# Message summation: re-dividing the building of the one-hot placement matrices between the Vector and Scalar engines

A Trainium2 kernel in raw Bass, reviewed for correctness before it was run.

## The reference

~~~python
import numpy as np
import jax
import jax.numpy as jnp
def _softmax(x, axis=-1):
    return jax.nn.softmax(x, axis=axis)
def _gelu(x):
    return jax.nn.gelu(x, approximate=True)
def _silu(x):
    return jax.nn.silu(x)
def _sigmoid(x):
    return jax.nn.sigmoid(x)
def _layernorm(x, axis=-1, eps=1e-05):
    m = jnp.mean(x, axis=axis, keepdims=True)
    v = jnp.var(x, axis=axis, keepdims=True)
    return (x - m) / jnp.sqrt(v + eps)
def _scatter_add(tgt, idx, src, axis=0):
    return tgt.at[idx].add(src)
def _segment_sum(src, seg, n):
    return jax.ops.segment_sum(src, seg, n)
kernel_name = 'mk_gnn_preln_d2_gnn_r8_076e07'
def setup_inputs(seed: int=0):
    np.random.seed(seed)
    _w = jnp.asarray
    def _rec_inputs():
        import jax
        import jax.numpy as jnp
        _gk = jax.random.key(seed)
        x = -0.0003713 + 1 * jax.random.normal(jax.random.fold_in(_gk, 1), (6250, 256), jnp.float32)
        src = jax.random.randint(jax.random.fold_in(_gk, 2), (100000,), 0, 6250, jnp.int32)
        dst = jnp.minimum((6250 * jax.random.uniform(jax.random.fold_in(_gk, 3), (100000,)) ** 2.0).astype(jnp.int32), 49999)
        _o = jnp.argsort(dst, stable=True)
        src = src[_o]
        dst = dst[_o]
        edge_type_6 = jax.random.randint(jax.random.fold_in(_gk, 13), (100000,), 0, 6, jnp.int32)
        node_type_3 = jax.random.randint(jax.random.fold_in(_gk, 14), (6250,), 0, 3, jnp.int32)
        return (x, src, dst, edge_type_6, node_type_3)
    x, src, dst, edge_type_6, node_type_3 = _rec_inputs()
    def _L0_gnn_setup():
        import jax, jax.numpy as jnp
        import numpy as np
        N, E, D, T, R, H = (6250, 50000, 256, 3, 6, 4)
        DK = D // H
        OUT = H * DK
        LN_EPS = 1e-05
        key = jax.random.key(seed)
        ks = jax.random.split(key, 16)
        std = 0.02
        f32 = jnp.float32
        inp = {'x': jax.random.normal(ks[0], (N, D), f32), 'Wk': jax.random.normal(ks[1], (T, D, OUT), f32) * std, 'bk': jnp.zeros((T, OUT), f32), 'Wq': jax.random.normal(ks[2], (T, D, OUT), f32) * std, 'bq': jnp.zeros((T, OUT), f32), 'Wv': jax.random.normal(ks[3], (T, D, OUT), f32) * std, 'bv': jnp.zeros((T, OUT), f32), 'Wa': jax.random.normal(ks[4], (T, OUT, OUT), f32) * std, 'ba': jnp.zeros((T, OUT), f32), 'rel_pri': jnp.ones((R, H), f32), 'rel_att': jax.random.normal(ks[5], (R, H, DK, DK), f32) * (1.0 / np.sqrt(DK)), 'rel_msg': jax.random.normal(ks[6], (R, H, DK, DK), f32) * (1.0 / np.sqrt(DK)), 'skip': jnp.ones((T,), f32), 'ln_g': jnp.ones((T, OUT), f32), 'ln_b': jnp.zeros((T, OUT), f32), 'node_type': jax.random.randint(ks[7], (N,), 0, T), 'edge_src': jax.random.randint(ks[8], (E,), 0, N), 'edge_dst': jax.random.randint(ks[9], (E,), 0, N), 'edge_type': jax.random.randint(ks[10], (E,), 0, R), 'n_heads': H}
        return inp
    _L0_gnn_all = _L0_gnn_setup()
    _L0_gnn_in = {k: v for k, v in _L0_gnn_all.items() if k in ('Wk', 'bk', 'Wq', 'bq', 'Wv', 'bv', 'Wa', 'ba', 'rel_pri', 'rel_att', 'rel_msg', 'skip', 'ln_g', 'ln_b')}
    del _L0_gnn_all
    def _L1_gnn_setup():
        import jax, jax.numpy as jnp
        import numpy as np
        N = 6250
        E = 100000
        IN = 256
        H = 4
        C = 64
        NEG_SLOPE = 0.2
        BN_EPS = 1e-05
        key = jax.random.key(seed)
        ks = jax.random.split(key, 6)
        feature = jax.random.normal(ks[0], (N, IN), jnp.float32)
        edge_index = jax.random.randint(ks[1], (2, E), 0, N, dtype=jnp.int64)
        W = jax.random.normal(ks[2], (IN, H * C), jnp.float32) * 0.05
        att_src = jax.random.normal(ks[3], (H, C), jnp.float32) * 0.1
        att_dst = jax.random.normal(ks[4], (H, C), jnp.float32) * 0.1
        bias = jnp.zeros((H * C,), jnp.float32)
        gamma = jnp.ones((H * C,), jnp.float32)
        beta = jnp.zeros((H * C,), jnp.float32)
        return {'feature': feature, 'edge_index': edge_index, 'W': W, 'att_src': att_src, 'att_dst': att_dst, 'bias': bias, 'gamma': gamma, 'beta': beta}
    _L1_gnn_all = _L1_gnn_setup()
    _L1_gnn_in = {k: v for k, v in _L1_gnn_all.items() if k in ('W', 'att_src', 'att_dst', 'bias', 'gamma', 'beta')}
    del _L1_gnn_all
    return {'x': x, 'src': src, 'dst': dst, 'edge_type_6': edge_type_6, 'node_type_3': node_type_3, 'L0_gnn_Wk': _L0_gnn_in['Wk'], 'L0_gnn_bk': _L0_gnn_in['bk'], 'L0_gnn_Wq': _L0_gnn_in['Wq'], 'L0_gnn_bq': _L0_gnn_in['bq'], 'L0_gnn_Wv': _L0_gnn_in['Wv'], 'L0_gnn_bv': _L0_gnn_in['bv'], 'L0_gnn_Wa': _L0_gnn_in['Wa'], 'L0_gnn_ba': _L0_gnn_in['ba'], 'L0_gnn_rel_pri': _L0_gnn_in['rel_pri'], 'L0_gnn_rel_att': _L0_gnn_in['rel_att'], 'L0_gnn_rel_msg': _L0_gnn_in['rel_msg'], 'L0_gnn_skip': _L0_gnn_in['skip'], 'L0_gnn_ln_g': _L0_gnn_in['ln_g'], 'L0_gnn_ln_b': _L0_gnn_in['ln_b'], 'L1_gnn_W': _L1_gnn_in['W'], 'L1_gnn_att_src': _L1_gnn_in['att_src'], 'L1_gnn_att_dst': _L1_gnn_in['att_dst'], 'L1_gnn_bias': _L1_gnn_in['bias'], 'L1_gnn_gamma': _L1_gnn_in['gamma'], 'L1_gnn_beta': _L1_gnn_in['beta']}
def reference(x, src, dst, edge_type_6, node_type_3, L0_gnn_Wk, L0_gnn_bk, L0_gnn_Wq, L0_gnn_bq, L0_gnn_Wv, L0_gnn_bv, L0_gnn_Wa, L0_gnn_ba, L0_gnn_rel_pri, L0_gnn_rel_att, L0_gnn_rel_msg, L0_gnn_skip, L0_gnn_ln_g, L0_gnn_ln_b, L1_gnn_W, L1_gnn_att_src, L1_gnn_att_dst, L1_gnn_bias, L1_gnn_gamma, L1_gnn_beta):
    import jax
    import jax.numpy as jnp
    def _L0_gnn_ref(x, Wk, bk, Wq, bq, Wv, bv, Wa, ba, rel_pri, rel_att, rel_msg, skip, ln_g, ln_b, node_type, edge_src, edge_dst, edge_type, n_heads):
        import jax, jax.numpy as jnp
        import numpy as np
        N, E, D, T, R, H = (6250, 50000, 256, 3, 6, 4)
        DK = D // H
        OUT = H * DK
        LN_EPS = 1e-05
        n, d = x.shape
        r, h = rel_pri.shape
        dk = rel_att.shape[-1]
        out_dim = h * dk
        ar = jnp.arange(n)
        def typed_linear(inp_, W, b):
            y = jnp.einsum('ni,tio->tno', inp_, W) + b[:, None, :]
            return y[node_type, ar]
        k = typed_linear(x, Wk, bk).reshape(n, h, dk)
        q = typed_linear(x, Wq, bq).reshape(n, h, dk)
        v = typed_linear(x, Wv, bv).reshape(n, h, dk)
        k_rel = jnp.einsum('nhd,rhde->rnhe', k, rel_att)
        v_rel = jnp.einsum('nhd,rhde->rnhe', v, rel_msg)
        key_e = k_rel[edge_type, edge_src]
        val_e = v_rel[edge_type, edge_src]
        att = (q[edge_dst] * key_e).sum(-1) * rel_pri[edge_type] / jnp.sqrt(jnp.float32(dk))
        seg = edge_dst * r + edge_type
        S = n * r
        amax = jax.ops.segment_max(att, seg, num_segments=S)
        amax = jax.lax.stop_gradient(jnp.where(jnp.isfinite(amax), amax, 0.0))
        ex = jnp.exp(att - amax[seg])
        denom = jax.ops.segment_sum(ex, seg, num_segments=S)
        w = ex / denom[seg]
        hsum = jax.ops.segment_sum(w[:, :, None] * val_e, seg, num_segments=S)
        cnt = jax.ops.segment_sum(jnp.ones((seg.shape[0],), x.dtype), seg, num_segments=S)
        t_rel = hsum.reshape(n, r, out_dim)
        present = cnt.reshape(n, r) > 0
        nrel = jnp.maximum(present.sum(-1), 1).astype(x.dtype)
        t = (t_rel * present[..., None].astype(x.dtype)).sum(1) / nrel[:, None]
        trans = typed_linear(t, Wa, ba)
        alpha = jax.nn.sigmoid(skip)[node_type][:, None]
        out = trans * alpha + x * (1.0 - alpha)
        mu = out.mean(-1, keepdims=True)
        var = out.var(-1, keepdims=True)
        normed = (out - mu) * jax.lax.rsqrt(var + LN_EPS) * ln_g[node_type] + ln_b[node_type]
        has_msg = present.any(-1)[:, None]
        return jnp.where(has_msg, normed, x)
    def _L1_gnn_ref(feature, edge_index, W, att_src, att_dst, bias, gamma, beta):
        import jax, jax.numpy as jnp
        import numpy as np
        N = 6250
        E = 100000
        IN = 256
        H = 4
        C = 64
        NEG_SLOPE = 0.2
        BN_EPS = 1e-05
        n = feature.shape[0]
        x = (feature @ W).reshape(n, H, C)
        a_src = jnp.einsum('nhc,hc->nh', x, att_src)
        a_dst = jnp.einsum('nhc,hc->nh', x, att_dst)
        loop = jnp.arange(n, dtype=edge_index.dtype)
        src = jnp.concatenate([edge_index[0], loop])
        dst = jnp.concatenate([edge_index[1], loop])
        e = jax.nn.leaky_relu(a_src[src] + a_dst[dst], NEG_SLOPE)
        m = jax.ops.segment_max(e, dst, num_segments=n)
        ex = jnp.exp(e - m[dst])
        denom = jax.ops.segment_sum(ex, dst, num_segments=n)
        alpha = ex / denom[dst]
        msg = x[src] * alpha[:, :, None]
        out = jax.ops.segment_sum(msg, dst, num_segments=n)
        h = out.reshape(n, H * C) + bias
        mu = jnp.mean(h, axis=0)
        var = jnp.var(h, axis=0)
        h = (h - mu) * jax.lax.rsqrt(var + BN_EPS) * gamma + beta
        h = jax.nn.elu(h)
        return feature + h
    edge_index = jnp.stack([src, dst])
    h = jnp.maximum(_layernorm(x, axis=-1), 0.0)
    x = x + _L0_gnn_ref(h, L0_gnn_Wk, L0_gnn_bk, L0_gnn_Wq, L0_gnn_bq, L0_gnn_Wv, L0_gnn_bv, L0_gnn_Wa, L0_gnn_ba, L0_gnn_rel_pri, L0_gnn_rel_att, L0_gnn_rel_msg, L0_gnn_skip, L0_gnn_ln_g, L0_gnn_ln_b, node_type_3, src, dst, edge_type_6, 4)
    h = jnp.maximum(_layernorm(x, axis=-1), 0.0)
    x = x + _L1_gnn_ref(h, edge_index, L1_gnn_W, L1_gnn_att_src, L1_gnn_att_dst, L1_gnn_bias, L1_gnn_gamma, L1_gnn_beta)
    return x
_drawn_inputs = setup_inputs
def setup_inputs(seed=0):
    import zlib
    import numpy as np
    out = dict(_drawn_inputs(seed))
    spreads = {'L0_gnn_bk': (0.0, 0.8),
     'L0_gnn_bq': (0.0, 0.8),
     'L0_gnn_bv': (0.0, 0.295),
     'L0_gnn_ba': (0.0, 0.1),
     'L0_gnn_rel_pri': (1.0, 0.6),
     'L0_gnn_skip': (1.0, 0.2),
     'L0_gnn_ln_g': (1.0, 0.2),
     'L0_gnn_ln_b': (0.0, 0.1),
     'L1_gnn_bias': (0.0, 0.8),
     'L1_gnn_gamma': (1.0, 0.2),
     'L1_gnn_beta': (0.0, 0.1)}
    factors = {'L0_gnn_Wk': 8.0, 'L0_gnn_Wq': 8.0, 'L0_gnn_rel_att': 8.0}
    for name, (base, spread) in spreads.items():
        noise = np.random.default_rng([zlib.crc32(name.encode()), seed]).standard_normal(out[name].shape)
        drawn = base * np.exp(spread * noise) if base else spread * noise
        out[name] = jnp.asarray(drawn.astype(out[name].dtype))
    for name, factor in factors.items():
        out[name] = (out[name] * factor).astype(out[name].dtype)
    return out
~~~

## The kernel before

This version passed the check below.

Parts that the change does not touch are left out, as marked.

~~~python
from contextlib import ExitStack
import concourse.bass as bass
from concourse import mybir
from concourse.alu_op_type import AluOpType as ALU
P = 128
N, D, H, DK, R, T = 6250, 256, 4, 64, 6, 3
E = 100000
NB = -(-N // P)
NP = NB * P
NLAST = N - (NB - 1) * P
SUP = 2 * P
NS = 392
EP = NS * SUP
PADDST = NP - 1
NV = NS + NB - 1
VT = 4
NT = NV // VT
NC = 2 * NV
LV = NV * SUP
GR = P // H
SL = LV // GR
CT = 8
CW = NC // CT
ROW1 = D + H
MSG = D + 2 * H
BIG = 1e30
SB = 51
PADS = 5
XG = 7
HROW = D + 4
HB = 6
EARLY = 24
EPS = 1e-5
SLOPE = 0.2
assert NV % VT == 0 and LV % GR == 0 and NC % CT == 0 and EP >= E + 1 and NS % 4 == 0
F32, BF16, I32, I16 = mybir.dt.float32, mybir.dt.bfloat16, mybir.dt.int32, mybir.dt.int16
ACT = mybir.ActivationFunctionType
AX = mybir.AxisListType
ds, ts = bass.ds, bass.ts
F_DST, F_KV, F_SRC, F_REL, F_FIRST, F_LAST, NF = 0, 1, 2, 3, 4, 5, 6
# ... lines 41 to 47 left out
class Stage(ExitStack):
# ... lines 49 to 51 left out
    def sem(self, name):
        self.sems.append(self.nc.alloc_semaphore(name))
# ... lines 54 to 60 left out
def scratch(nc):
    def d(name, shape, dt=F32):
        return nc.dram_tensor(name, shape, dt, kind="Internal").ap()
# ... lines 64 to 75 left out
def consts(nc, ctx, ntype, xs):
    def sb(name, shape, dt=F32):
        return ctx.enter_context(nc.sbuf_tensor(name, shape, dt))
    c = dict(ident=sb("ident", [P, P]), identb=sb("identb", [P, P], BF16), ones=sb("ones", [P, P]),
# ... lines 80 to 82 left out
             x_in=[nc.alloc_semaphore(f"x_in{g}") for g in range(XG)], t_in=nc.alloc_semaphore("type_in"))
    sem = nc.alloc_semaphore("const_done")
# ... lines 85 to 114 left out
def order_nodes(nc, ctx):
    def sb(name, shape, dt=F32):
        return ctx.enter_context(nc.sbuf_tensor(name, shape, dt))
    return dict(tm=sb("tm", [NB, T, P]), posi=sb("tposi", [P, NB], I32), padi=sb("tpadi", [P, PADS], I32), styp=sb("styp", [1, SB], I32))
def order_edges(nc, c, dr, src, dst, etype, o, x, xs):
    EQ, EC = 125, E // 125
    PC = E // 20
    G = 8
    fields = (("dst_o", dst), ("src_o", src), ("rel_o", etype))
    with Stage(nc) as tmp:
        def sb(name, shape, dt=F32):
            return tmp.enter_context(nc.sbuf_tensor(name, shape, dt))
        cur = sb("o_cur", [EQ, 3, EC], I32)
        flag = sb("o_flag", [1, 1], I32)
        with Stage(nc) as chk:
            nxt = chk.enter_context(nc.sbuf_tensor("o_next", [EQ, EC], I32))
            down = chk.enter_context(nc.sbuf_tensor("o_down", [EQ, EC], F32))
            total = chk.enter_context(nc.sbuf_tensor("o_total", [EQ, 1], F32))
            ps = chk.enter_context(nc.psum_tensor("o_ps", [P, 512], F32))
            s_z, s_in, s_cp, s_t, s_p, s_st = (chk.sem(n) for n in ("o_z", "o_in", "o_cp", "o_t", "o_p", "o_st"))
            s_type, s_place, s_iota = (chk.sem(n) for n in ("o_type", "o_place", "o_iota"))
            def small(name, shape):
                return chk.enter_context(nc.sbuf_tensor(name, shape, F32))
# ... lines 138 to 153 left out
            ps2 = chk.enter_context(nc.psum_tensor("o_ps2", [P, 512], F32))
            with nc.Block() as block:
# ... lines 156 to 180 left out
                def _(dve):
# ... lines 182 to 224 left out
                    dve.wait_ge(s_p, 1)
                    step(nc.vector.tensor_scalar(flag[:], ps[0:1, 0:1], 1.0, None, ALU.min))
                @block.tensor
                def _(pe):
# ... lines 229 to 238 left out
def rank_edges(nc, dr, dst, fields, cur, EQ, EC, PC, G, tmp):
    def sb(name, shape, dt=F32):
        return tmp.enter_context(nc.sbuf_tensor(name, shape, dt))
# ... lines 242 to 318 left out
def edge_tables(nc, ctx, o):
    def keep(name, shape, dt=F32):
        return ctx.enter_context(nc.sbuf_tensor(name, shape, dt))
# ... lines 322 to 325 left out
def prepare_edges(nc, v, c, dr, src, dst, etype, o, xs, mv, scale, shift, weights, given):
    tm = o["tm"]
    Q = NS // 4
    full, rest = divmod(E, SUP)
    tail = full - 3 * Q
    with Stage(nc) as tmp:
        def sb(name, shape, dt=F32):
            return tmp.enter_context(nc.sbuf_tensor(name, shape, dt))
# ... lines 334 to 365 left out
        psum = tmp.enter_context(nc.psum_tensor("ps_prep", [P, 4, 512], F32))
# ... lines 367 to 373 left out
        with nc.Block() as block:
            @block.gpsimd
            def _(pool):
# ... lines 377 to 400 left out
                for b in range(NB):
                    if b == EARLY:
                        records()
                    n = NLAST if b == NB - 1 else P
                    pool.wait_ge(h_set, b + 1)
                    nc.gpsimd.indirect_dma_start(out=dr["hsort"], out_offset=bass.IndirectOffsetOnAxis(ap=o["posi"][0:n, b:b + 1], axis=0),
# ... lines 407 to 443 left out
            def _(dve):
                step = Chain(dve, sem("prep_steps"))
                tt, tsc = nc.vector.tensor_tensor, nc.vector.tensor_scalar
                GX = NB // XG
# ... lines 448 to 453 left out
                for g in range(XG):
                    dve.wait_ge(c["x_in"][g], 32 if g == XG - 1 else 16)
                    for b in range(g * GX, (g + 1) * GX):
                        nc.vector.bn_stats(stats[:, b], xs[:, b]).then_inc(s_bn, 1)
# ... lines 458 to 480 left out
                dve.wait_ge(s_ps, 1)
                step(tsc(turn[0:NB - 1], psum[0:NB - 1, 0, 0:1], float(NS - 1), pplus[0:NB - 1, 0:1], ALU.min, ALU.add))
                tsc(cmp[0:NB - 1], viota[0:NB - 1], turn[0:NB - 1, 0:1], None, ALU.is_ge).then_inc(s_cmp, 1)
                dve.wait_ge(s_ps, 2)
# ... lines 485 to 538 left out
            def _(act):
                GX = NB // XG
# ... lines 541 to 581 left out
WEIGHTS = (("wkv", 2 * T * 2 * D), ("wq", 2 * T * D), ("rel", 2 * 2 * R * DK), ("pri", R * H))
EARLY_ROOM = sum(n for _, n in WEIGHTS)
def projection_weights(nc, early):
    w, at = dict(w_in=nc.alloc_semaphore("pj_w_in")), 0
# ... lines 586 to 603 left out
def project(nc, c, dr, v, qs, q_back, weights, a):
    K3 = 65
    W = 2 * D
    with Stage(nc) as tmp:
        def sb(name, shape, dt=F32):
            return tmp.enter_context(nc.sbuf_tensor(name, shape, dt))
# ... lines 610 to 624 left out
        psT = tmp.enter_context(nc.psum_tensor("psT", [P, 512], F32))
        psKV = tmp.enter_context(nc.psum_tensor("psKV", [P, 512], F32))
        psQ = tmp.enter_context(nc.psum_tensor("psQ", [P, 512], F32))
        psU = tmp.enter_context(nc.psum_tensor("psU", [P, 512], F32))
        psR = tmp.enter_context(nc.psum_tensor("psR", [P, 4, 512], F32))
# ... lines 630 to 637 left out
        LO, HI = 3, 47
        def blk(b):
            return 0 <= b < SB if isinstance(b, int) else True
        def later(b, n=1):
            return b >= n if isinstance(b, int) else True
        def sweep(engine, step):
            def place(n):
# ... lines 645 to 652 left out
        with nc.Block() as block:
# ... lines 654 to 720 left out
            def _(dve):
# ... lines 722 to 735 left out
                nc.vector.tensor_copy(bias[64:96], raw[64:96]).then_inc(ready, 1)
                def places(b, m, q):
                    dve.wait_ge(h_in[m], 16 * (q + 1))
                    if later(b, 4):
# ... lines 740 to 761 left out
                def step(at):
# ... lines 763 to 768 left out
                    if blk(at(2)[0]):
                        places(*at(2))
                places(0, 0, 0)
                sweep(dve, step)
            @block.tensor
            def _(pe):
# ... lines 775 to 783 left out
                def product(b, m, q):
                    if isinstance(b, int):
                        kind = pe.value_load(v["styp"][0:1, b:b + 1], min_val=0, max_val=T - 1)
                    else:
                        if m == LO % 4:
                            pe.load(regs, v["styp"][0:1, ds(b, 4)])
# ... lines 790 to 835 left out
GS = 4
SLOTS = 4 * GS
NI = NC // SLOTS
def edge_scores(nc, c, dr, v, layer, table, index, node, width, node_in, early):
    L = layer
    vcol = D if L == 0 else 0
    cols = D if L == 0 else 2 * H
    with Stage(nc) as tmp:
        def sb(name, shape, dt=F32):
            return tmp.enter_context(nc.sbuf_tensor(f"{name}{L}", shape, dt))
# ... lines 846 to 852 left out
        att = early[:, 0:H * NC].rearrange("p (h n) -> p h n", h=H)
        own = sb("own", [P, H, NC]) if L == 1 else None
        stage = early[0:CW, H * NC:H * NC + 2 * H * P].rearrange("c (n h p) -> c n h p", n=2, h=H)
        psB = tmp.enter_context(nc.psum_tensor(f"psB{L}", [P, 2, 512], F32))
        psD = tmp.enter_context(nc.psum_tensor(f"psD{L}", [P, 4, 512], F32))
        psX = tmp.enter_context(nc.psum_tensor(f"psX{L}", [P, 2, 512], F32))
        got = [sem(f"got{k}_") for k in range(SLOTS)]
        kept = [sem(f"kept{g}_") for g in range(SLOTS // GS)]
        used, bc_done, off_done, hot_done, dst_done, prod_done, sc_done, sc_kept = map(sem, (
            "used", "bc_done", "off_done", "hot_done", "dst_done", "prod_done", "sc_done", "sc_kept"))
        tr_done, tr_out = map(sem, ("atr_done", "atr_out"))
        wr = [sem("awr0_"), sem("awr1_")]
        NX = CT * (1 + (L == 1))
        with nc.Block() as block:
# ... lines 867 to 877 left out
            def _(sp):
# ... lines 879 to 886 left out
                for n in range(NX):
                    a = dr["att"] if n < CT else dr["self_"]
                    sp.wait_ge(tr_out, n + 1)
                    sp.dma_start(a.rearrange("h (t c p) -> t c h p", t=CT, p=P)[n % CT], stage[:, n % 2]).then_inc(wr[n % 2], 16)
# ... lines 891 to 895 left out
            def _(pe):
# ... lines 897 to 899 left out
                with pe.Fori(0, NI) as i:
# ... lines 901 to 908 left out
                    for t in range(SLOTS // 2):
                        if t + 1 < SLOTS // 2:
                            spread_places(t + 1)
                        pe.wait_ge(hot_done, i * (SLOTS // 2) + t + 1)
                        for j in range(2):
                            k = 2 * t + j
# ... lines 915 to 917 left out
                for n in range(NX):
                    a = att if n < CT else own
                    if n == 0:
                        pe.wait_ge(sc_kept, 2 * NI if L == 1 else NI)
                    if n >= 2:
                        pe.wait_ge(tr_out, n - 1)
# ... lines 924 to 927 left out
            def _(act):
                act.sem_inc(off_done, 2)
                with act.Fori(0, NI) as i:
                    for t in range(SLOTS // 2):
                        V = i * (SLOTS // 2) + t
# ... lines 933 to 935 left out
                        act.wait_ge(dst_done, 2 * V)
                        nc.scalar.activation(hot[:, t % 2], off[:, t % 2], ACT.Relu, bias=1.0, scale=-1.0).then_inc(hot_done, 1)
            @block.vector
            def _(dve):
# ... lines 940 to 942 left out
                with dve.Fori(0, NI) as i:
                    K = i * SLOTS
# ... lines 945 to 947 left out
                    for k in range(SLOTS):
                        dve.wait_ge(got[k], 16 * (i + 1))
                        dve.wait_ge(dst_done, K + k + 5)
                        if L == 0:
# ... lines 952 to 954 left out
                            if k:
                                reduce_(k - 1)
                        else:
                            nc.vector.tensor_tensor(sc[:, k], rows[:, k, D:D + H], psD[:, k % 4, 0:H], ALU.add).then_inc(sc_done, 1)
                            nc.vector.tensor_copy(own[:, :, ds(K + k, 1)].rearrange("p h o -> p (h o)"), psD[:, k % 4, H:2 * H]).then_inc(prod_done, 1)
                        if k % GS == GS - 1:
                            if L == 0:
                                dve.wait_ge(prod_done, K + k + 5)
                            else:
                                dve.wait_ge(sc_done, K + k + 5)
                            dve.sem_inc(used, GS)
# ... lines 966 to 982 left out
def softmax_by_relation(nc, c, dr):
    with Stage(nc) as tmp:
        def sb(name, shape, dt=F32):
            return tmp.enter_context(nc.sbuf_tensor(name, shape, dt))
# ... lines 987 to 997 left out
        psE = tmp.enter_context(nc.psum_tensor("s_psE", [P, 2, 512], F32))
        psB = tmp.enter_context(nc.psum_tensor("s_psB", [P, 2, 512], F32))
        psF = tmp.enter_context(nc.psum_tensor("s_psF", [P, 512], F32))
# ... lines 1001 to 1005 left out
        with nc.Block() as block:
# ... lines 1007 to 1016 left out
            def _(act):
                act.wait_ge(f_in, 16 * (H + 1))
                def masks(n):
                    r = n % R
                    if n:
                        act.wait_ge(placed, min(n, R))
                        act.wait_ge(same, n)
                    nc.scalar.activation(mk[:], rel[:], ACT.Abs, scale=-1.0, bias=c["iota"][:, r:r + 1]).then_inc(far, 1)
# ... lines 1025 to 1065 left out
            def _(dve):
# ... lines 1067 to 1071 left out
                step(tsc(la[:], la[:], -BIG, None, ALU.mult))
                step(scan(pf[:], fi[:], fi[:], 0.0, ALU.add, ALU.min))
                step(scan(sf[:][:, ::-1], la[:][:, ::-1], la[:][:, ::-1], 0.0, ALU.add, ALU.min))
                nc.vector.tensor_copy(edge[:, 0, 0:1], pf[:, SL - 1:SL]).then_inc(f_row, 1)
                nc.vector.tensor_copy(edge[:, 0, 1:2], sf[:, 0:1]).then_inc(f_row, 1)
                dve.wait_ge(f_turn, 1)
                step(nc.vector.tensor_copy(flag[:].rearrange("o k p -> o (k p)"), psF[0:1, 0:2 * P]))
                def forward(n):
                    b = n % 2
                    op0, op1, low = (ALU.add, ALU.max, -BIG) if n < R else (ALU.mult, ALU.add, 0.0)
                    if n < R:
                        dve.wait_ge(mask, n + 1)
                        tt(x[b][:], att[:], mk[:], ALU.add).then_inc(placed, 1)
                    else:
                        stt(out=x[b][:], in0=rel[:], scalar=float(n - R), in1=att[:], op0=ALU.is_equal, op1=ALU.mult).then_inc(placed, 1)
                    dve.wait_ge(placed, n + 1)
                    scan(x[b][:], fi[:], x[b][:], low, op0, op1).then_inc(fw_done, 1)
                    dve.wait_ge(fw_done, n + 1)
                def backward(n):
                    b = n % 2
                    op0, low = (ALU.add, -BIG) if n < R else (ALU.mult, 0.0)
                    if n >= 2:
                        dve.wait_ge(turned, n - 1)
# ... lines 1095 to 1099 left out
                def rows(n):
                    b = n % 2
                    op0, op1, low = (ALU.add, ALU.max, -BIG) if n < R else (ALU.mult, ALU.add, 0.0)
                    dve.wait_ge(turned, n + 1)
                    nc.vector.tensor_copy(row[:, b].rearrange("o k p -> o (k p)"), psE[0:1, b, 0:2 * P]).then_inc(taken, 1)
# ... lines 1105 to 1109 left out
                def total(n, ahead=None):
                    b = n % 2
                    op0, op1 = (ALU.add, ALU.max) if n < R else (ALU.mult, ALU.add)
                    dve.wait_ge(returned, n + 1)
                    nc.vector.tensor_copy(back[:, b], psB[:, b, 0:2]).then_inc(topped, 1)
# ... lines 1115 to 1121 left out
                    dve.wait_ge(same, n + 1)
                    dve.wait_ge(s_set, 1 if n < R else 2)
                    nc.vector.copy_predicated(sel[:], eq[b][:].bitcast(I16), x[b][:]).then_inc(used, 1)
                def pair(n):
# ... lines 1126 to 1140 left out
                step(nc.vector.memset(ran[:], 0.0))
                dve.wait_ge(s_ex, 1)
                for n in range(R, 2 * R, 2):
                    pair(n)
                dve.wait_ge(used, 2 * R)
                step(nc.vector.reciprocal(sel[:], sel[:]))
                tt(att[:], att[:], sel[:], ALU.mult).then_inc(s_w, 1)
def sum_messages(nc, c, dr, v, layer, weights, nh, acc):
    L = layer
    width = D + nh
    V8 = SLOTS // 2
    with Stage(nc) as tmp:
        def sb(name, shape, dt=F32):
            return tmp.enter_context(nc.sbuf_tensor(f"{name}{L}", shape, dt))
        def sem(name):
            return tmp.sem(f"{name}{L}")
        win = sb("win", [CW, 2, nh, P])
        w = sb("wgt", [P, NC, nh])
        rows = sb("vrows", [P, SLOTS, D])
        wv = sb("wv", [P, SLOTS, width])
        hot = sb("vhot", [P, SLOTS, P])
        far = sb("vfar", [P, GS, P])
        run = sb("run", [P, V8, MSG])
        psW = tmp.enter_context(nc.psum_tensor(f"psW{L}", [P, 2, 1024], F32))
        psM = tmp.enter_context(nc.psum_tensor(f"psM{L}", [P, 4, 512], F32))
        w_in = [sem("w_in0_"), sem("w_in1_")]
        loaded = [sem(f"loaded{g}_") for g in range(4)]
        wv_done = [sem("wv_even_"), sem("wv_odd_")]
        w_tr, w_out, ww_done, hot_done, far_done, last_hot, m_done, run_done, kept = map(sem, (
            "w_tr", "w_out", "ww_done", "vhot_done", "vfar_done", "vhot_last", "m_done", "run_done", "sum_kept"))
        NG = SLOTS // GS
        def weigh(engine, ops, i, g):
            engine.wait_ge(loaded[g], 16 * (i + 1))
            engine.wait_ge(m_done, i * V8 + 2 * g + 2)
            ops.tensor_tensor(
                wv[:, g * GS:(g + 1) * GS, 0:D].rearrange("p k (h d) -> p k h d", h=H),
                rows[:, g * GS:(g + 1) * GS].rearrange("p k (h d) -> p k h d", h=H),
                w[:, ts(i * NG + g, GS), 0:H].unsqueeze(3).to_broadcast([P, GS, H, DK]), ALU.mult).then_inc(wv_done[g % 2], 1)
        with nc.Block() as block:
            @block.sync
            def _(sp):
                for t in range(CT):
                    if t >= 2:
                        sp.wait_ge(w_tr, t - 1)
                    sp.dma_start(win[:, t % 2], weights.rearrange("h (t c p) -> t c h p", t=CT, p=P)[t]).then_inc(w_in[t % 2], 16)
                with sp.Fori(0, NI) as i:
                    for g in range(NG):
                        sp.wait_ge(wv_done[g % 2], i * (NG // 2) + g // 2 + 1)
                        o = dr["val"].rearrange("(i k p) d -> i p k d", k=GS, p=P)[ds(i * NG + g, 1)]
                        sp.dma_start(rows[:, g * GS:(g + 1) * GS], o.rearrange("o p k d -> (o p) k d")).then_inc(loaded[g], 16)
            @block.scalar
            def _(act):
                act.sem_inc(kept, V8)
                act.wait_ge(w_out, CT)
                def beside(i, g):
                    act.wait_ge(m_done, i * V8 + 2 * g + 2)
                    nc.scalar.copy(wv[:, g * GS:(g + 1) * GS, D:width], w[:, ts(i * NG + g, GS)]).then_inc(ww_done, 1)
                regs = [act.alloc_register(f"sblk{t}") for t in range(4)]
                def keep(i, visits):
                    if visits[0] % 4 == 0:
                        act.load(regs, v["blk"][0:1, ds(i * V8 + visits[0], 4)])
                    for t in visits:
                        V = i * V8 + t
                        blk = act.snap(regs[t % 4], min_val=0, max_val=NB - 1)
                        act.wait_ge(run_done, V + 5)
                        act.wait_ge(kept, V + V8)
                        nc.scalar.copy(acc[:, ds(blk, 1)].rearrange("p o d -> p (o d)"), run[:, t]).then_inc(kept, 1)
                def places(i):
                    g = NG - 1
                    for k in range(GS):
                        ins = nc.scalar.activation(far[:, k], c["iota"][:], ACT.Abs, scale=-1.0, bias=v["dr"][:, ds(i * SLOTS + (g * GS + k), 1)])
                    ins.then_inc(far_done, 1)
                    act.wait_ge(far_done, i + 1)
                    act.wait_ge(m_done, i * V8 + 2 * g + 2)
                    nc.scalar.activation(hot[:, g * GS:(g + 1) * GS], far[:], ACT.Relu, bias=1.0, scale=-1.0).then_inc(last_hot, 1)
                def turn(i, first=False):
                    for g in range(NG):
                        if g == 2:
                            places(i)
                        beside(i, g)
                        if g >= 2:
                            keep(i, (2 * g - 4, 2 * g - 3))
                        elif not first:
                            keep(i - 1, (2 * g + 4, 2 * g + 5))
                turn(0, True)
                with act.Fori(1, NI) as i:
                    turn(i)
                keep(NI - 1, range(4, V8))
            @block.gpsimd
            def _(pool):
                pool.sem_inc(wv_done[1], NG // 2)
                pool.wait_ge(w_out, CT)
                with pool.Fori(0, NI) as i:
                    for g in range(1, NG, 2):
                        pool.wait_ge(hot_done, i * (NG - 1) + min(g + 1, NG - 1))
                        weigh(pool, nc.gpsimd, i, g)
            @block.tensor
            def _(pe):
                pe.sem_inc(m_done, V8)
                for t in range(CT):
                    pe.wait_ge(w_in[t % 2], 16 * (t // 2 + 1))
                    if t >= 2:
                        pe.wait_ge(w_out, t - 1)
                    for h in range(nh):
                        ins = nc.tensor.transpose(psW[:, t % 2, h * P:h * P + CW], win[:, t % 2, h], c["ident"][0:CW, 0:CW])
                    ins.then_inc(w_tr, 1)
                with pe.Fori(0, NI) as i:
                    for t in range(V8):
                        if t % 2 == 0:
                            if t // 2 < NG - 1:
                                pe.wait_ge(hot_done, i * (NG - 1) + t // 2 + 1)
                            else:
                                pe.wait_ge(last_hot, i + 1)
                            pe.wait_ge(wv_done[t // 2 % 2], (i + 1) * (NG // 2) + t // 4 + 1)
                            pe.wait_ge(ww_done, i * NG + t // 2 + 1)
                        pe.wait_ge(run_done, i * V8 + t + 1)
                        for j in range(2):
                            ins = nc.tensor.matmul(psM[:, t % 4, 0:width], hot[:, 2 * t + j], wv[:, 2 * t + j], start=(j == 0), stop=(j == 1))
                        ins.then_inc(m_done, 1)
            @block.vector
            def _(dve):
                dve.sem_inc(wv_done[0], NG // 2)
                for t in range(CT):
                    dve.wait_ge(w_tr, t + 1)
                    nc.vector.tensor_copy(w[:, t * CW:(t + 1) * CW].rearrange("p c h -> p h c"),
                                          psW[:, t % 2].rearrange("p (h c) -> p h c", c=P)[:, 0:nh, 0:CW]).then_inc(w_out, 1)
                dve.sem_inc(run_done, 3)
                nc.vector.memset(run[:], 0.0).then_inc(run_done, 1)
                dve.wait_ge(w_out, CT)
                def add(i, t):
                    V = i * V8 + t
                    dve.wait_ge(m_done, V + 1 + V8)
                    dve.wait_ge(run_done, V + 4)
                    dve.wait_ge(kept, V + 1)
                    nc.vector.scalar_tensor_tensor(out=run[:, t, 0:width], in0=run[:, (t - 1) % V8, 0:width], scalar=v["same"][:, ds(V, 1)],
                                                   in1=psM[:, t % 4, 0:width], op0=ALU.mult, op1=ALU.add).then_inc(run_done, 1)
                def places(i, g):
                    dve.wait_ge(m_done, i * V8 + 2 * g + 2)
                    nc.vector.tensor_tensor(hot[:, g * GS:(g + 1) * GS], c["iota"][:].unsqueeze(1).to_broadcast([P, GS, P]),
                                            v["dr"][:, ts(i * NG + g, GS)].unsqueeze(2).to_broadcast([P, GS, P]),
                                            ALU.is_equal).then_inc(hot_done, 1)
                def turn(i, first=False):
                    for g in range(0, NG, 2):
                        weigh(dve, nc.vector, i, g)
                        places(i, g)
                        if g + 1 < NG - 1:
                            places(i, g + 1)
                        if g:
                            for t in range(4):
                                add(i, t)
                        elif not first:
                            for t in range(4, V8):
                                add(i - 1, t)
                turn(0, True)
                with dve.Fori(1, NI) as i:
                    turn(i)
                for t in range(V8 - 4, V8):
                    add(NI - 1, t)
def node_layer(nc, c, dr, v, xs, acc, scale, shift, a):
    W1 = D + 2 * H
    K3 = 64 + T
    with Stage(nc) as tmp:
        def sb(name, shape, dt=F32):
            return tmp.enter_context(nc.sbuf_tensor(name, shape, dt))
        def sem(name):
            return tmp.sem(name)
        wa = sb("wa", [P, 2, T, D])
        w = sb("wlin", [P, 2, W1])
        wT = sb("w1T", [P, 2, D])
        am = sb("attm", [P, 2, 2 * H])
        raw = sb("l_raw", [96, 3 * D])
        rest = sb("l_rest", [96, 3 * D])
        mid = sb("l_mid", [96, 3 * D], BF16)
        gb = sb("l_gb", [96, 3 * D], BF16)
        kinds = sb("l_kinds", [96, NB, P], BF16)
        gate = sb("gate", [P, T])
        al, om, has, no, tb = (sb(n, [P, NB]) for n in ("l_al", "l_om", "l_has", "l_no", "l_tb"))
        ct = sb("l_ct", [P, T, NB])
        hks, hkb, hns, hnb = (sb(n, [P, NB]) for n in ("l_hks", "l_hkb", "l_hns", "l_hnb"))
        hT = sb("l_hT", [P, 2, 2 * P])
        msg = sb("l_msg", [P, 2, D])
        x1 = sb("l_x1", [P, 2, D])
        hk, hn, xh, o, h1 = (sb(n, [P, 2, D]) for n in ("l_hk", "l_hn", "l_xh", "l_o", "l_h1"))
        z = sb("l_z", [P, D])
        y = sb("l_y", [P, D])
        b1, b2 = sb("l_b1", [P, 6]), sb("l_b2", [P, 6])
        m1, m2 = sb("l_m1", [P, 2, 2]), sb("l_m2", [P, 2, 2])
        d1, d2 = sb("l_d1", [P, 2]), sb("l_d2", [P, 2])
        r1, r2, f2 = sb("l_r1", [P, 2]), sb("l_r2", [P, 2]), sb("l_f2", [P, 2])
        hT1 = sb("l_hT1", [P, 2 * P])
        out = sb("l_out", [P, 2, ROW1])
        node = sb("node", [P, NB, 2 * H])
        score = sb("l_score", [P, NB, 2 * H])
        part = sb("nodepart", [P, NB, SPL, 2 * H], BF16)
        psA, psB, psC, psT, psU, psP = (tmp.enter_context(nc.psum_tensor(n, [P, 512], F32))
                                        for n in ("l_psA", "l_psB", "l_psC", "l_psT", "l_psU", "l_psP"))
        zero, w_in, gt, pre, wt, wt_out, watt, watt_out, ready = map(sem, (
            "l_zero", "l_w_in", "l_gate", "l_pre", "l_wt", "l_wto", "l_watt", "l_watto", "l_ready"))
        copied, turned = sem("l_copied"), sem("l_turned")
        tr, hT_done, a_done, b_done, c_done, mix, sq1, scaled, x_done = map(sem, (
            "l_tr", "l_hTd", "l_a", "l_b", "l_c", "l_mix", "l_sq1", "l_scaled", "l_x"))
        sq2, norm2, h1_done, tr1, hT1_done, p_done, out_done, hk_done, xh_done, sum_done, part_done = map(sem, (
            "l_sq2", "l_norm2", "l_h1d", "l_tr1", "l_hT1d", "l_p", "l_outd", "l_hkd", "l_xhd", "l_sumd", "l_part"))
        kept = [sem("l_kept0"), sem("l_kept1")]
        M1, M2, M3 = 6, 5, 3
        LO, HI = 5, 47
        def blk(b):
            return 0 <= b < NB if isinstance(b, int) else True
        def later(b):
            return b > 0 if isinstance(b, int) else True
        def sweep(engine, step):
            for j in range(-1, LO):
                step(j, j % 2, j // 2)
            with engine.Fori(0, (HI - LO) // 2) as i:
# ... lines 1355 to 1362 left out
        with nc.Block() as block:
# ... lines 1364 to 1414 left out
            def _(act):
# ... lines 1416 to 1418 left out
                def step(j, par, half):
# ... lines 1420 to 1436 left out
                    if blk(b):
                        act.wait_ge(p_done, b + 1)
                        if isinstance(b, int):
                            if b >= 2:
                                act.wait_ge(kept[q], 16 * (b // 2))
                        else:
                            act.wait_ge(kept[q], 16 * (half - 2 + par))
                        nc.scalar.copy(score[:, ds(b, 1)].rearrange("p o n -> p (o n)"), psP[:, D:W1])
# ... lines 1445 to 1631 left out
CH = 16
CV = CH // 2
NCH = NC // CH
NBUF = 3
GRP = 4
NGRP = CH // GRP
HT = H * CH
CS = CH + 1
SPL = 3
def attend_layer1(nc, c, dr, v):
    with Stage(nc) as tmp:
        def sb(name, shape, dt=F32):
            return tmp.enter_context(nc.sbuf_tensor(name, shape, dt))
# ... lines 1645 to 1666 left out
        psD = tmp.enter_context(nc.psum_tensor("g_psD", [P, CH, SPL, 2 * H], F32))
        psZ = tmp.enter_context(nc.psum_tensor("g_psZ", [P, 512], F32))
        psY = tmp.enter_context(nc.psum_tensor("g_psY", [P, 512], F32))
        psW = tmp.enter_context(nc.psum_tensor("g_psW", [P, 512], F32))
        psM = tmp.enter_context(nc.psum_tensor("g_psM", [P, 4, 512], F32))
# ... lines 1672 to 1682 left out
        cf_done, cb_done, seed, back_done, bk_in, top_done, mt_done, d_done, df_done, exp_done, fx_done = map(sem, (
            "g_cf", "g_cb", "g_seed", "g_backd", "g_bkin", "g_topd", "g_mt", "g_dd", "g_df", "g_exp", "g_fxd"))
        en_done, own_done, f_done, ff_done, rs_done, hot_done, far_done, wt_done, wv_done, sum_done, run_done, col = map(sem, (
            "g_en", "g_own", "g_f", "g_ff", "g_rs", "g_hotd", "g_fard", "g_wt", "g_wv", "g_sum", "g_rund", "g_col"))
        def chunk(i):
# ... lines 1688 to 1694 left out
        with nc.Block() as block:
# ... lines 1696 to 1749 left out
            def _(act):
                def places_of_edges(i, g):
                    n = NGRP * i + g
                    for k in range(GRP):
                        K = i * CH + g * GRP + k
                        ins = nc.scalar.activation(far[:, n % 2, k], c["iota"][:], ACT.Abs, scale=-1.0, bias=v["dr"][:, K:K + 1])
                        if k == GRP - 1:
                            ins.then_inc(far_done, 1)
                    act.wait_ge(far_done, n + 1)
                    if i:
                        act.wait_ge(sum_done, CV * (i - 1) + 2 * g + 2)
                        if g == 0 and i > 1:
                            act.wait_ge(ff_done, i - 1)
                    nc.scalar.activation(hot[:, g * GRP:(g + 1) * GRP], far[:, n % 2], ACT.Relu, bias=1.0, scale=-1.0).then_inc(hot_done, 1)
                def entering(i):
                    act.wait_ge(cf_done, i + 1)
# ... lines 1766 to 1788 left out
            def _(pe):
# ... lines 1790 to 1823 left out
                def older(i):
                    pe.wait_ge(f_done, i)
                    pe.wait_ge(hot_done, NGRP * i + 1)
                    if i > 1:
                        pe.wait_ge(rs_done, 2 * (i - 1))
                    nc.tensor.matmul(factor, hot[0:1, 0], fx[0:1], start=True, stop=True).then_inc(ff_done, 1)
                def scatter(i, g):
                    pe.wait_ge(hot_done, NGRP * i + g + 1)
                    pe.wait_ge(wv_done, NGRP * i + g + 1)
                    pe.wait_ge(own_done, i + 1)
                    for t in (2 * g, 2 * g + 1):
                        V = CV * i + t
# ... lines 1836 to 1865 left out
            def _(dve):
# ... lines 1867 to 1919 left out
                def below_max(i):
# ... lines 1921 to 1926 left out
                    if i:
# ... lines 1928 to 1930 left out
                        dve.wait_ge(df_done, 2 * i - 1)
                        tsc(fx[:], fx[:], 0.0, None, ALU.min).then_inc(df_done, 1)
                def own_weights(i):
                    b = i % NBUF
# ... lines 1935 to 1955 left out
                def add(i, t):
                    V = CV * i + t
# ... lines 1958 to 1960 left out
                    if i and t % 4 == 0:
                        dve.wait_ge(saved[t // 4], 16 * i)
                    before = run[:, t - 1] if t else base[:]
                    stt(out=run[:, t], in0=before, scalar=v["same"][:, V:V + 1], in1=psM[:, V % 4, 0:MSG], op0=ALU.mult, op1=ALU.add).then_inc(run_done, 1)
                places_of_nodes(0)
# ... lines 1966 to 2005 left out
def finish(nc, c, dr, v, xs, a, out):
    with Stage(nc) as tmp:
        def sb(name, shape, dt=F32):
            return tmp.enter_context(nc.sbuf_tensor(name, shape, dt))
# ... lines 2010 to 2026 left out
        psS = tmp.enter_context(nc.psum_tensor("psS", [P, 3, 512], F32))
# ... lines 2028 to 2034 left out
        def count(b, k):
            return NLAST if b * G7 + k == NB - 1 else P
        with nc.Block() as block:
            @block.gpsimd
# ... lines 2039 to 2108 left out
            def _(dve):
# ... lines 2110 to 2173 left out
                def result(b):
                    dve.wait_ge(ex_done, b + 1)
                    x_ = xs[:, group(b)]
                    stt(out=x_, in0=ex[:, b % 2], scalar=1.0, in1=x_, op0=ALU.min, op1=ALU.add).then_inc(o_done, 1)
                for b in range(NG7):
                    normed(b)
                    result(b)
_INS = ['x', 'src', 'dst', 'edge_type_6', 'node_type_3', 'L0_gnn_Wk', 'L0_gnn_bk', 'L0_gnn_Wq', 'L0_gnn_bq',
# ... lines 2182 to 2184 left out
def program(nc, out, a):
    with ExitStack() as ctx:
        def sb(name, shape, dt=F32):
            return ctx.enter_context(nc.sbuf_tensor(name, shape, dt))
        dr = scratch(nc)
        xs = sb("xs", [P, NB, D])
        c = consts(nc, ctx, a['node_type_3'], xs)
        places = order_nodes(nc, ctx)
        order_edges(nc, c, dr, a['src'], a['dst'], a['edge_type_6'], places, a['x'], xs)
        src, dst, etype = (dr[n].rearrange("e o -> (e o)") for n in ("src_o", "dst_o", "rel_o"))
        mv = sb("mv", [P, NB, 2])
        scale = sb("scale", [P, NB])
        shift = sb("shift", [P, NB])
        q_back = nc.alloc_semaphore("q_back")
        v = edge_tables(nc, ctx, places)
        with nc.sbuf_tensor("early", [P, EARLY_ROOM], F32) as early:
            weights = projection_weights(nc, early)
            prepare_edges(nc, v, c, dr, src, dst, etype, places, xs, mv, scale, shift, weights, a)
            with nc.sbuf_tensor("qs", [P, NB, D], F32) as qs:
                project(nc, c, dr, v, qs, q_back, weights, a)
                edge_scores(nc, c, dr, v, 0, dr["kv"][0:N * R], v["kvi"], qs, 2 * D, q_back, early)
        softmax_by_relation(nc, c, dr)
        with nc.sbuf_tensor("acc", [P, NB, MSG], F32) as acc:
# ... lines 2208 to 2211 left out
def kernel(**inputs):
# ... lines 2213 to 2217 left out
    for name in _INS:
        a = np.ascontiguousarray(inputs[name])
        arrays[f"in_{name}"] = a
        args[name] = nc.dram_tensor(f"in_{name}", a.shape, mybir.dt.from_np(a.dtype), kind="ExternalInput").ap()
    out = nc.dram_tensor("out_0", (N, D), F32, kind="ExternalOutput").ap()
# ... lines 2223 to 2226 left out
~~~

## The change

Each trip of `sum_messages` builds four groups of one-hot matrices, and the Vector engine built three of them beside its weighing and adding. The change gives both odd groups to the Scalar engine, which forms |iota − dr| in `far` and then relu(1 − far) in `hot`. The Vector engine keeps the even groups. The counts that the Tensor engine and GpSimd wait on become two per trip on `hot_done` and two on `last_hot`.

~~~diff
--- before.py
+++ after.py
@@ -1204,20 +1204,20 @@
                         blk = act.snap(regs[t % 4], min_val=0, max_val=NB - 1)
                         act.wait_ge(run_done, V + 5)
                         act.wait_ge(kept, V + V8)
                         nc.scalar.copy(acc[:, ds(blk, 1)].rearrange("p o d -> p (o d)"), run[:, t]).then_inc(kept, 1)
-                def places(i):
-                    g = NG - 1
+                def places(i, g):
+                    n = i * (NG // 2) + g // 2 + 1
                     for k in range(GS):
                         ins = nc.scalar.activation(far[:, k], c["iota"][:], ACT.Abs, scale=-1.0, bias=v["dr"][:, ds(i * SLOTS + (g * GS + k), 1)])
                     ins.then_inc(far_done, 1)
-                    act.wait_ge(far_done, i + 1)
+                    act.wait_ge(far_done, n)
                     act.wait_ge(m_done, i * V8 + 2 * g + 2)
                     nc.scalar.activation(hot[:, g * GS:(g + 1) * GS], far[:], ACT.Relu, bias=1.0, scale=-1.0).then_inc(last_hot, 1)
                 def turn(i, first=False):
                     for g in range(NG):
-                        if g == 2:
-                            places(i)
+                        if g % 2 == 0:
+                            places(i, g + 1)
                         beside(i, g)
                         if g >= 2:
                             keep(i, (2 * g - 4, 2 * g - 3))
                         elif not first:
@@ -1231,9 +1231,9 @@
                 pool.sem_inc(wv_done[1], NG // 2)
                 pool.wait_ge(w_out, CT)
                 with pool.Fori(0, NI) as i:
                     for g in range(1, NG, 2):
-                        pool.wait_ge(hot_done, i * (NG - 1) + min(g + 1, NG - 1))
+                        pool.wait_ge(hot_done, i * (NG // 2) + g // 2 + 1)
                         weigh(pool, nc.gpsimd, i, g)
             @block.tensor
             def _(pe):
                 pe.sem_inc(m_done, V8)
@@ -1246,12 +1246,9 @@
                     ins.then_inc(w_tr, 1)
                 with pe.Fori(0, NI) as i:
                     for t in range(V8):
                         if t % 2 == 0:
-                            if t // 2 < NG - 1:
-                                pe.wait_ge(hot_done, i * (NG - 1) + t // 2 + 1)
-                            else:
-                                pe.wait_ge(last_hot, i + 1)
+                            pe.wait_ge((hot_done, last_hot)[t // 2 % 2], i * (NG // 2) + t // 4 + 1)
                             pe.wait_ge(wv_done[t // 2 % 2], (i + 1) * (NG // 2) + t // 4 + 1)
                             pe.wait_ge(ww_done, i * NG + t // 2 + 1)
                         pe.wait_ge(run_done, i * V8 + t + 1)
                         for j in range(2):
@@ -1282,10 +1279,8 @@
                 def turn(i, first=False):
                     for g in range(0, NG, 2):
                         weigh(dve, nc.vector, i, g)
                         places(i, g)
-                        if g + 1 < NG - 1:
-                            places(i, g + 1)
                         if g:
                             for t in range(4):
                                 add(i, t)
                         elif not first:
~~~

## The check

The check is the build for the chip, then a run in the instruction-level simulator with its race detector on. The run must end, and the outputs must be finite and agree with the reference within bounds. The ways it can end:

A. it passes
B. a data race: two accesses to the same memory (SBUF, PSUM or DRAM) that nothing orders, a PSUM bank conflict among them
C. a semaphore race: a wait that different increments can meet, or an increment or clear that is not ordered with a wait and can change what the wait sees
D. deadlock or hang: instructions wait on each other for ever, whether the build finds the cycle, the simulator stops, or the run times out
E. NaN or inf turns up in an output or on the way
F. wrong values: finite, but they differ from the reference by more than the check allows
G. a read of memory that was never written or still holds another tile's data, or an access out of bounds
H. the build refuses the kernel: no space, an operand or instruction that the hardware rules do not allow, or a check of the builder such as low-precision accumulation
I. the chip stops the program with an error

## The review, before the run

Sizes: SLOTS = 16, GS = 4, so NG = 4 and V8 = 8. NV = 440, NC = 880, NI = 55.

**Counts, checked.**
- `hot_done`: the Vector engine now places groups 0 and 2, two increments per trip. The Tensor engine waits for 2i+1 at t=0 and 2i+2 at t=4. This matches.
- `last_hot`: the Scalar engine places groups 1 and 3. The Tensor engine waits for 2i+1 at t=2 and 2i+2 at t=6. This matches.
- `far_done`: one increment per call, and n = 2i+1 for g=1 and 2i+2 for g=3. This matches, in the peeled turn as well.
- GpSimd waits for 2i+1 and 2i+2 on `hot_done`. This is pacing only, since `weigh` does not touch `hot`. Its data is covered by `loaded`, `m_done` and `w_out`.
- Each of these semaphores has one incrementing engine.

**Reuse of `hot`.** The Relu waits `m_done >= i*V8 + 2*g + 2`. With the initial V8 increment, that means visits 2g and 2g+1 of the previous trip are multiplied. Safe for g=1 and g=3.

**Deadlock.** `places(i, 1)` needs visit 3 of trip i−1. `keep(i-1, (2, 3))` has already waited for the add of that visit, so the new wait is already met. `places(i, 3)` keeps its old position and wait. The Vector engine's `places(i, 0)` and `places(i, 2)` do not depend on GpSimd's work of the same group pair. No cycle found.

**Values.** relu(1 − |dr − iota|) equals `is_equal` on integers, and group 3 already used it. The column index `i * SLOTS + (g * GS + k)` is right for g=1. PSUM use is unchanged.

**Least trusted: `far`.** It is one buffer, `[P, GS, P]`, now filled twice per trip. The Relu of `places(i, 1)` reads all of it, and the Abs instructions of `places(i, 3)` overwrite it. No wait inside `places` stands between them. `far_done` covers the Abs writes, not the Relu's read, and no Scalar engine wait uses `last_hot`.

In the steady loop another wait helps. Between the two calls come `keep(i-1, (4, 5))` and `keep(i-1, (6, 7))`, each with `act.wait_ge(kept, V + V8)`. That wait requires an earlier Scalar copy issued after the Relu to have completed, so the Relu is finished too. From `places(i, 3)` to `places(i+1, 1)`, the keeps of visits 0 to 3 do the same.

In `turn(0, True)` the branch `elif not first` skips those keeps. The order becomes: Relu of group 1, `beside(0, 0)`, `beside(0, 1)`, then Abs of group 3 into `far`. The waits in `beside` are `m_done >= 2` and `m_done >= 4`. The Tensor engine's opening `pe.sem_inc(m_done, V8)` meets both, and neither says anything about the Relu. Only Scalar program order separates the read from the overwrite.

Before the change there was one fill per trip, with eight keeps between fills. The last of those waited through `run_done` on a matmul that had waited on `last_hot`, so the read was properly ordered.

Whether program order on one engine is enough for a write after a read is the open question. The kernel suggests it is not. `keep` waits on its own `kept` before a possible rewrite of the same `acc` block. The `mask` code in `softmax_by_relation` waits on `same` before rewriting `mk`. `attend_layer1` double-buffers the same scratch as `far[:, n % 2, k]`, so its next `far_done` wait covers the earlier Relu. A strict detector would report Relu read against Abs write on `far` in the first turn of layer 0. If same-engine write-after-read is exempt, nothing else stands in the way of a pass.

Chances: A 0.37, B 0.56, C 0.02, D 0.02, E 0.005, F 0.01, G 0.005, H 0.01, I 0.
Forecast: B

## The result

The version failed with a data race.

~~~text
RaceCondition: Single-core race (core 0)
WRITE(vfar0) without proper synchronization with prior op READ(vfar0) which is Activation instruction #1338, but this WRITE is only synchronized with Activation instructions through #1337.
Prior Instruction I-8065 : ACT Activation wait:S[m_done0]>=4 out=[dt.float32@vhot0_set+512:[[2048, 128], [1, 512]]] in=[dt.float32@vfar0_set:[[512, 128], [1, 512]], 1, -1, 0] func=ActivationFunctionType.Relu  update:S[vhot_last0]++1
Current Instruction I-8070 : ACT Activation out=[dt.float32@vfar0_set:[[512, 128], [1, 128]]] in=[dt.float32@iota_set:[[128, 128], [1, 128]], dt.float32@dr_set+12:[[880, 128], [1, 1]], -1, 0] func=ActivationFunctionType.Abs 
~~~

## The repair

A later version passed the same check. Against the failing version:

~~~diff
--- before.py
+++ after.py
@@ -1201,18 +1201,20 @@
                         act.load(regs, v["blk"][0:1, ds(i * V8 + visits[0], 4)])
                     for t in visits:
                         V = i * V8 + t
                         blk = act.snap(regs[t % 4], min_val=0, max_val=NB - 1)
                         act.wait_ge(run_done, V + 5)
                         act.wait_ge(kept, V + V8)
                         nc.scalar.copy(acc[:, ds(blk, 1)].rearrange("p o d -> p (o d)"), run[:, t]).then_inc(kept, 1)
                 def places(i, g):
                     n = i * (NG // 2) + g // 2 + 1
+                    if not isinstance(n, int) or n > 1:
+                        act.wait_ge(last_hot, n - 1)
                     for k in range(GS):
                         ins = nc.scalar.activation(far[:, k], c["iota"][:], ACT.Abs, scale=-1.0, bias=v["dr"][:, ds(i * SLOTS + (g * GS + k), 1)])
                     ins.then_inc(far_done, 1)
                     act.wait_ge(far_done, n)
                     act.wait_ge(m_done, i * V8 + 2 * g + 2)
                     nc.scalar.activation(hot[:, g * GS:(g + 1) * GS], far[:], ACT.Relu, bias=1.0, scale=-1.0).then_inc(last_hot, 1)
                 def turn(i, first=False):
                     for g in range(NG):
                         if g % 2 == 0:
~~~

## Why

`far` is one scratch buffer, `[P, GS, P]`. Each call of `places` fills it with four Abs activations and then reads all of it with one Relu. The change calls `places` twice per trip, for groups 1 and 3, so the second fill of a trip overwrites what the first Relu of that trip read.

Inside `places`, the wait `act.wait_ge(far_done, n)` orders the Abs writes before the Relu's read. `act.wait_ge(m_done, ...)` protects `hot`. Nothing there orders a Relu's read before the next call's Abs write.

The tool message counts out to trip 0.
- The prior Relu writes `vhot0` at offset 512, which is group 1 (1 · GS · P). It waits for `m_done0` at 4, which is i·8 + 2·1 + 2 with i = 0.
- The current Abs takes its bias from `dr` column 12, which is i·16 + g·4 + k with i = 0, g = 3, k = 0.

So this is the first Abs of `places(0, 3)` in `turn(0, True)`.

The Scalar engine's order there is:
1. Four Abs for group 1, the wait `far_done` >= 1, and the Relu.
2. `beside(0, 0)`, which waits for `m_done` >= 2. `elif not first` is false, so there is no `keep`.
3. `beside(0, 1)`, which waits for `m_done` >= 4. Again there is no `keep`.
4. The first Abs for group 3, with no wait of its own.

Both `m_done` waits are met by `pe.sem_inc(m_done, V8)`, which adds 8 at the start, so they say nothing about the Relu. The last wait on Scalar work is `far_done` >= 1, fired by the fourth Abs. That fits "only synchronized with Activation instructions through #1337", one before the Relu, #1338. The message also shows that the detector does not take program order on the Scalar engine as enough for this write after a read.

In the steady loop, other code happens to give the order. Between `places(i, 1)` and `places(i, 3)` stand `keep(i - 1, (4, 5))` and `keep(i - 1, (6, 7))`. The wait `kept >= V + V8` for visit 5 needs the copy of visit 4, which is issued after the Relu. Between `places(i, 3)` and the next trip's `places(i + 1, 1)`, the keeps of visits 0 to 3 do the same. By this reading only the peeled turn is open (not run). The version before filled `far` once per trip, with eight keeps between two fills, so the peeled turn held no second fill.

The repair is two lines at the head of `places`:

`if not isinstance(n, int) or n > 1:`
`act.wait_ge(last_hot, n - 1)`

`last_hot` rises by one when each Relu completes, and `n - 1` is the number of Relus before this call. For the failing pair n = 2, so the Abs now waits until the group 1 Relu is done. The first call, n = 1, has nothing to wait for and skips it. This is a real order between the read and the overwrite. It cannot hang, because the Relu it waits for stands earlier in the same engine's program and does not depend on this wait. In the loop the wait looks redundant beside the keeps, but it frees `places` from depending on them.

The renumbered waits on `hot_done` in GpSimd and the Tensor engine, the Tensor engine's choice between `hot_done` and `last_hot`, and the removal of the Vector engine's `places(i, g + 1)` have nothing to do with the race. The repair leaves them all unchanged and passes.

The evidence does not settle whether a wait in the peeled turn alone would be enough, nor whether two halves of `far` would pass as well (neither was run).

## On a chip

Nothing shown settles harm on the chip. The Trainium skill's PSUM page calls the Scalar engine's queue strictly FIFO, and two copies stand between the Relu and the overwriting Abs, so a write overtaking the read looks unlikely. The skill's VectorE page does report stale reads between consecutive instructions of one engine without a semaphore, but that is a read after a write; no page measures this write after a read on the Scalar engine.

## The review in hindsight

The review named the letter, the buffer and the trip. The deciding step was to ask what each wait between the two fills proves about the Relu: "The Tensor engine's opening `pe.sem_inc(m_done, V8)` meets both, and neither says anything about the Relu." Walking the peeled `turn(0, True)` apart from the steady loop then showed that the keeps are missing there.

It left 0.37 for a pass because it was open whether the detector exempts a write after a read on one engine. Part of its evidence on that point was weak. `keep` waiting on `kept` before a rewrite of `acc` is a write after a write. The `same` wait before rewriting `mk` depends on lines that are left out, so who increments it cannot be read above.

The sound precedent was `far[:, n % 2, k]` in `attend_layer1`. There the Abs of fill n + 1 are issued after the Relu of fill n, so the wait inside fill n + 1, for `far_done` >= n + 2, covers that Relu before fill n + 2 reuses its half.

## What to carry to other kernels

When a change uses a single-buffered scratch more often per trip, find for each refill the wait that proves the previous read has finished, also when reader and writer run on one engine. A semaphore that counts the fills does not cover the reader that follows the last of them. Trace the peeled first turn on its own: waits that order the steady loop may be skipped there, or be met in advance by an initial increment.
